# A change to a kernel

A Trainium2 kernel in raw Bass. Each change is traced through the code before it is run; then its result is given, and at the end why.

## The inputs

From the reference program:

~~~python
kernel_name = 'mk_adaln_attn_ffn_d1_seqx_r8_79da38'
~~~

The reference program's inputs, by name, type and shape:

~~~text
x: float32 [8, 128, 512]
itok_Bx16_0_63: int32 [8, 16]
itok_B_207_1644: int32 [8]
itok_B_1_14: int32 [8]
L0_cond_Wq: float32 [4096, 512]
L0_cond_Wk: float32 [1024, 512]
L0_cond_Wv: float32 [1024, 512]
L0_cond_Wo: float32 [512, 4096]
L0_cond_q_norm_w: float32 [128]
L0_cond_k_norm_w: float32 [128]
L0_cond_k_cache: float32 [64, 32, 8, 128]
L0_cond_v_cache: float32 [64, 32, 8, 128]
L0_attn_w_gate: float32 [1376, 512]
L0_attn_w_up: float32 [1376, 512]
L0_attn_w_down: float32 [512, 1376]
L0_cond2_weight: float32 [16, 512, 512]
L0_ffn_packed_w: int32 [131072]
L0_ffn_packed_b: int32 [256]
L0_ffn_scale_w: float32 []
L0_ffn_scale_b: float32 []
~~~

## The kernel

This version passes the check below. Parts that the changes do not touch are left out, as marked.

~~~python
import math
from contextlib import ExitStack
import concourse.bass as bass
from concourse import mybir
F32 = mybir.dt.float32
F32R = mybir.dt.float32r
BF16 = mybir.dt.bfloat16
I32 = mybir.dt.int32
U32 = mybir.dt.uint32
U16 = mybir.dt.uint16
ALU = mybir.AluOpType
ACT = mybir.ActivationFunctionType
P = 128
B, S, DM = 8, 128, 512
D, HQ, HK = 128, 32, 8
REP = HQ // HK
PAGES, PSIZE, NPP = 64, 32, 16
L = NPP * PSIZE
KEYS = L + S
HALF = KEYS // 2
NK = DM // P
NC = L // P
# ... lines 23 to 25 left out
STEPS = HK * B
# ... lines 27 to 29 left out
FI = 1376
# ... lines 31 to 37 left out
W_PIECES = [(slice(0, 2), slice(0, GQ)), (slice(2, NK), slice(0, GQ)), (slice(0, NK), slice(GQ, GW))]
WO_HALVES = [slice(0, REP // 2), slice(REP // 2, REP)]
# ... lines 40 to 43 left out
TOP = 16
GENERAL_LINKS = 1 + 4 * 31 - 1 + 6
# ... lines 46 to 56 stand in the diff
HIDE = 2.0 ** 100
SETUP_POOL = 3
TABLE_GROUPS = [slice(0, FIRST), slice(FIRST, 2 * FIRST), slice(2 * FIRST, B)]
PI_IN = 3.1415925
C_ID, C_INV, C_PART, C_LANE, C_RANK = 0, 128, 192, 193, 194
C_KEY = C_RANK + TOP
C_ALL = C_KEY + L
def live(s):
    return 0 <= s < STEPS
def wait(eng, sem, n):
    if n > 0:
        eng.wait_ge(sem, n)
# ... lines 69 to 76 left out
def adaln_attn_ffn(nc, xt, xn, lens, pages, ids, wqkv, wo, qw, kw, kc, vc, wg, wu, wd, wa, pw, pb, scales,
                   consts, out):
    with ExitStack() as whole:
        def semaphore(name):
            return whole.enter_context(nc.semaphore(name))
        def tensors(stack):
            return lambda name, shape, dt=F32: stack.enter_context(nc.sbuf_tensor(name, shape, dt))
        sb = tensors(whole)
        acc = sb("acc", [P, B, DM])
        cst = sb("cst", [P, C_KEY])
# ... lines 87 to 95 left out
        k_in = [semaphore(f"k_in{n}") for n in range(2)]
        v_in = [semaphore(f"v_in{n}") for n in range(2)]
# ... lines 98 to 101 left out
        wo_hi_done = semaphore("wo_hi_done")
# ... lines 103 to 105 left out
        sines_done = semaphore("sines_done")
        tables_done = [semaphore(f"tables_done{n}") for n in range(2)]
        pool_tables_done = [semaphore(f"pool_tables_done{n}") for n in range(2)]
# ... lines 109 to 112 left out
        idx_ready = semaphore("idx_ready")
# ... lines 114 to 147 left out
        o_projected = semaphore("o_projected")
        acc_added = semaphore("acc_added")
        wg_in = [semaphore(f"wg_in{n}") for n in range(2)]
        wg_hi_done = semaphore("wg_hi_done")
        wg_lo_done = semaphore("wg_lo_done")
        with ExitStack() as phase1:
# ... lines 154 to 159 left out
            def kv_ps(s):
                return value_ps if s < FIRST else proj_ps
# ... lines 162 to 171 stand in the diff
            rest_at = aligned(nc.sbuf_base)
            assert rest_at == weights_at + 4 * NK * FI * 4
            qa = sb("qa", [P, B, D])
            qb = sb("qb", [P, B, D])
            ka = sb("ka", [P, B, D])
            kb = sb("kb", [P, B, D])
# ... lines 178 to 192 left out
            wo_hi = sb("wo_hi", [P, REP, DM], F32R)
# ... lines 194 to 205 left out
            shift = sb("shift", [P, REP])
            sums = sb("sums", [P, REP])
# ... lines 208 to 214 stand in the diff
            by_batch = lambda k: acc[:, k, :].rearrange("p (b f) -> p b f", b=B)
            angle, turns, sines, cosines = (by_batch(k) for k in (0, 1, 5, 6))
# ... lines 217 to 220 left out
            signed = acc[:, 3, :].rearrange("p (n t d) -> p n t d", n=2, t=2)
# ... lines 222 to 228 left out
        wu_hi_done = semaphore("wu_hi_done")
        wu_lo_done = semaphore("wu_lo_done")
# ... lines 231 to 270 left out
        with ExitStack() as phase2:
# ... lines 272 to 276 left out
            def placed(at):
                def place(name, shape, dt=F32, size=4):
# ... lines 279 to 288 left out
            wu_raw, wu_lo = twice(weights_at + 2 * big, "wu", [NK, FI])
            wu_hi = nc.alloc_sbuf_tensor_at("wu_hi", [P, NK, FI], F32R, offset=weights_at + 3 * big)
            rest = [rest_at]
            place = placed(rest)
# ... lines 293 to 327 left out
            HT_JOBS = [FCH[0:4], FCH[4:8], FCH[8:]]
# ... lines 329 to 348 left out
                return (out_pss if n == 1 else turn_pss)[own(i)]
            packed_at = ht_at + NF * S * 4
# ... lines 351 to 360 stand in the diff
                    xt_b = xt.rearrange("p (b k t) -> p b k t", b=B, k=NK)
                    sp.dma_start(cst[:, :], consts[:, 0:C_KEY]).then_inc(const_in, 16)
                    sp.dma_start(lens_i[:, :], lens).then_inc(const_in, 16)
                    sp.dma_start(pages_i[:, :], pages).then_inc(pages_in, 16)
                    sp.dma_start(x_raw[:, 0, :, :], xt_b[:, 0, :, :]).then_inc(x_in[0], 16)
                    for n, (ks, cols) in enumerate(W_PIECES):
                        sp.dma_start(w_raw[:, ks, cols], wqkv[0, :, ks, cols]).then_inc(w0_in[n], 16)
                    sp.dma_start(qkw[:, 0, :], qw).then_inc(table_in, 16)
                    sp.dma_start(qkw[:, 1, :], kw).then_inc(table_in, 16)
                    sp.dma_start(x_raw[:, 1:FIRST, :, :], xt_b[:, 1:FIRST, :, :]).then_inc(x_in[1], 16)
                    sp.dma_start(key_no, consts[:, C_KEY:C_ALL]).then_inc(key_in, 16)
                    sp.dma_start(wo_raw[:, :, :], wo[0]).then_inc(wo_in, 16)
                    sp.dma_start(x_raw[:, FIRST:B, :, :], xt_b[:, FIRST:B, :, :]).then_inc(x_in[2], 16)
                    for g in range(1, HK):
# ... lines 375 to 379 left out
                        sp.dma_start(wo_raw[:, :, :], wo[g]).then_inc(wo_in, 16)
                    sp.dma_start(scl[:, :], scales).then_inc(scales_in, 16)
                    sp.dma_start(ids_sb, ids).then_inc(scales_in, 16)
                    for n in range(len(W_PIECES)):
                        sp.wait_ge(w_lo_done[n], HK)
                    sp.dma_start(wg_raw[:, 0:2, :], wg[:, 0:2, :]).then_inc(wg_in[0], 16)
                    for n in range(len(WO_HALVES)):
                        sp.wait_ge(wo_lo_done[n], HK)
                    sp.wait_ge(kv_projected, STEPS - B + 1)
                    sp.dma_start(wg_raw[:, 2:NK, :], wg[:, 2:NK, :]).then_inc(wg_in[1], 16)
                    sp.wait_ge(kv_projected, STEPS)
                    sp.dma_start(wu_raw[:, :, :], wu).then_inc(wu_in, 16)
                    sp.wait_ge(p_turned[NJ - 1], STEPS - 1)
# ... lines 393 to 400 left out
                    for b in range(B):
# ... lines 402 to 411 left out
                        sp.dma_start(xns[t][:, :], xn[b * S:(b + 1) * S, :]).then_inc(xn_last_in if t else xn_in, 16)
                        if b:
                            sp.wait_ge(res_done, b)
                            sp.dma_start(out[(b - 1) * S:b * S, :], acc[:, b - 1, :]).then_inc(out_done, 16)
                    sp.wait_ge(res_last_done, 1)
                    sp.dma_start(out[(B - 1) * S:B * S, :], acc[:, B - 1, :]).then_inc(out_done, 16)
                    sp.wait_ge(out_done, B * 16)
                @block.gpsimd
                def _(pool):
                    pool.memset(power[:, :], -0.5).then_inc(setup_pool, 1)
                    pool.memset(eps[:, :], D * EPS).then_inc(setup_pool, 1)
# ... lines 423 to 429 stand in the diff
                            wait(pool, sem, n)
# ... lines 431 to 444 stand in the diff
                            hold([(v_lo_done, s - 1)])
# ... lines 446 to 452 stand in the diff
                        pool.tensor_tensor(v_lo[:, b % 2, 0:NC, :], vg[:, b % 2, :, :],
                                           v_hi[:, b % 2, 0:NC, :].bitcast(F32), ALU.subtract)
                        pool.tensor_tensor(v_lo[:, b % 2, NC, :], vn[:, b % 4, :],
                                           v_hi[:, b % 2, NC, :].bitcast(F32), ALU.subtract).then_inc(v_lo_done, 1)
                    def norms(s, b):
                        wait(pool, squares_done, s + 1)
                        pool.tensor_tensor(ss_eps[:, :], ss[:, :], eps[:, :], ALU.add).then_inc(eps_added, 1)
                        wait(pool, eps_added, s + 1)
                        wait(pool, exp_done[REP - 1], s - 1)
                        pool.tensor_tensor(rstd[:, b % 2, :], ss_eps[:, :], power[:, :], ALU.pow)\
                            .then_inc(rstd_done, 1)
                    def step(s, b, g):
                        b1, b2, b3 = (b + 1) % B, (b + 2) % B, (b + 3) % B
                        if live(s + 2):
# ... lines 467 to 478 stand in the diff
                            .then_inc(ct_lo_done, 1)
                    def add_x(i):
# ... lines 481 to 486 left out
                        pool.tensor_tensor(x1s[t][:, :], x1s[t][:, :], xns[t][:, :], ALU.add).then_inc(x1_done, 1)
                    def add_bias(i):
                        t = own(i)
                        wait(pool, x1_done, i + 1)
                        pool.tensor_tensor(xns[t][:, :], x1s[t][:, :], bias[:, :], ALU.add).then_inc(x1b_done, 1)
# ... lines 492 to 496 left out
                    def add_int4(i):
# ... lines 498 to 500 left out
                        pool.tensor_tensor(acc[:, i, :], ys[t][:, :], xns[t][:, :], ALU.add).then_inc(res_done, 1)
# ... lines 502 to 509 left out
                    def add_bias_last():
                        wait(pool, x1_last_done, len(HALVES))
                        pool.tensor_tensor(xns[1][:, :], x1s[1][:, :], bias[:, :], ALU.add).then_inc(x1b_done, 1)
# ... lines 513 to 520 left out
                    def signed_weights():
                        lo, hi = slice(0, D // 2), slice(D // 2, D)
                        pool.wait_ge(table_in, 2 * 16)
                        for n, factor in enumerate((1.0, float(D) ** 0.5)):
                            pool.tensor_scalar(signed[:, n, 0, :], qkw[:, n, :], factor, None, ALU.mult)
# ... lines 526 to 544 stand in the diff
                    gather_k(1, 1, 0)
                    norms(0, 0)
                    gather_v(0, 0)
                    norms(1, 1)
                    gather_k(2, 2, 0)
                    gather_v(1, 1, ahead)
                    split_v(0, 0)
# ... lines 552 to 566 stand in the diff
                    for i in range(1, B - 1):
# ... lines 568 to 570 left out
                def _(pe):
                    def pair(hi, lo, at):
                        return hi[at], lo[at]
                    def project_q(s, b, g, ks):
                        if b == 0 and ks[0] in (0, 2):
                            wait(pe, w_lo_done[ks[0] // 2], g + 1)
# ... lines 577 to 588 left out
                    def project_kv(s, b, g, ks):
                        if ks[0] == 0:
                            if b == 0:
                                wait(pe, w_lo_done[2], g + 1)
                            if s < FIRST:
                                wait(pe, kv_copied, s)
                            else:
                                wait(pe, q_copied, s + 1)
                        for k in ks:
                            last = product3(pe, kv_ps(s)[:, 0:2 * D], (xt_hi[:, b, k, :], xt_lo[:, b, k, :]),
                                            (w_hi[:, k, GQ:GW], w_lo[:, k, GQ:GW]), k == 0, k == NK - 1)
                        if ks[-1] == NK - 1:
                            last.then_inc(kv_projected, 1)
                    def turn_cached_k(s, b):
                        wait(pe, p_lo_done[3], s - 1)
                        wait(pe, k_in[b % 2], (s // 2 + 1) * (NC * 16))
# ... lines 605 to 641 left out
                    def values(s, b, j):
                        if j == 0:
                            wait(pe, v_lo_done, s + 1)
                            if s == 0:
                                wait(pe, kv_copied, FIRST)
# ... lines 647 to 669 left out
                    def step(s, b, g):
                        b1, b2, b3 = (b + 1) % B, (b + 2) % B, (b + 3) % B
                        g3 = g + (b + 3) // B
# ... lines 673 to 686 left out
                        if live(s + 3):
                            project_q(s + 3, b3, g3, (3,))
                        if live(s + 2):
                            turn_cached_k(s + 2, b2)
                        if live(s):
# ... lines 692 to 707 stand in the diff
                            scores(s + 2, (0, 1))
                        if live(s):
                            project_o(s, b, g)
                        if live(s + 2):
# ... lines 712 to 738 left out
                    def front(i):
                        if i < 2:
                            wait(pe, kv_copied, STEPS)
                            wait(pe, acc_added, TAIL)
                            wait(pe, ct_copied, i)
                        elif i == 2:
                            wait(pe, max_done[REP - 1], STEPS)
# ... lines 746 to 755 left out
                    def gate(i, bank, ks=range(NK)):
# ... lines 757 to 761 left out
                        if i == 0:
                            wait(pe, max_done[3 if bank == 2 else 2], STEPS)
                        if i == 1:
                            if bank:
                                wait(pe, p_lo_done[NJ - 1 if bank == 2 else NJ - 2], STEPS)
                            else:
                                wait(pe, acc_added, ALL_ADDED)
                        last = products(i % 2, (wg_hi, wg_lo), bank, ks)
                        if bank == end:
                            last.then_inc(gated, 1)
# ... lines 772 to 778 stand in the diff
                    def turn_h(i, n):
# ... lines 780 to 790 left out
                        to = h_ps(i, n)
# ... lines 792 to 976 left out
                def _(act):
                    def split_w(g, n):
                        ks, cols = W_PIECES[n]
                        if g == 0:
                            act.wait_ge(w0_in[n], 16)
                        else:
                            wait(act, w_in, g * 16)
                        if n < 2:
                            wait(act, q_chunks, g * (B * Q_CALLS) - (0 if n else Q_CALLS - 1))
# ... lines 986 to 995 stand in the diff
                        wait(act, squares_done, s)
                        act.activation(qk[:, 0:REP, :].rearrange("p h d -> p (h d)"), proj_ps[:, :], ACT.Copy)\
                            .then_inc(q_copied, 1)
                    def copy_kv(s, b):
# ... lines 1000 to 1002 left out
                        act.activation(vn[:, b % 4, :], kv_ps(s)[:, D:2 * D], ACT.Copy).then_inc(kv_copied, 1)
                    def split_v(s, b):
                        wait(act, v_in[b % 2], (s // 2 + 1) * (NC * 16))
                        wait(act, kv_copied, s + 1)
                        act.activation(v_hi[:, b % 2, 0:NC, :], vg[:, b % 2, :, :], ACT.Copy)
                        act.activation(v_hi[:, b % 2, NC, :], vn[:, b % 4, :], ACT.Copy).then_inc(v_hi_done, 1)
# ... lines 1009 to 1015 left out
                    def split_cached_k(s):
                        wait(act, kc_turned, s + 1)
                        act.activation(kt_hi[:, 0:L], turn_ps[0][:, :], ACT.Copy).then_inc(kc_hi_done, 1)
                    def split_q(s):
                        wait(act, q_turned, s + 1)
                        act.activation(qt_hi[:, :], turn_ps[1][:, :], ACT.Copy).then_inc(q_hi_done, 1)
                    def split_new_k(s):
                        wait(act, kn_turned, s + 1)
                        act.activation(kt_hi[:, L:KEYS], turn_ps[0][:, 0:P], ACT.Copy).then_inc(kn_hi_done, 1)
                    def exps(s, b, heads):
                        if heads[0] == 0:
                            wait(act, recip_done, s)
                        for h in heads:
                            wait(act, shift_done[h], s + 1)
                            row = probs[:, b % 2, h, :]
                            act.activation(row, row, ACT.Exp, bias=shift[:, h:h + 1],
                                           scale=rstd[:, b % 2, h:h + 1], accum_out=sums[:, h:h + 1])\
                                .then_inc(exp_done[h], 1)
                    def split_probs(s, b, j):
                        wait(act, p_turned[j], s + 1)
                        act.activation(pt_hi[:, (b + j) % 2, :], turn_ps[1 - j % 2][:, :], ACT.Copy)\
                            .then_inc(p_hi_done[j], 1)
                    def split_o(s):
                        wait(act, valued, s + 1)
                        act.activation(ot_hi[:, :], value_ps[:, :], ACT.Copy).then_inc(o_hi_done, 1)
# ... lines 1041 to 1062 stand in the diff
                            split_up(2)
                        if live(s):
# ... lines 1065 to 1070 stand in the diff
                            front(0)
                        if live(s + 2):
# ... lines 1073 to 1082 stand in the diff
                            front(1)
                        if s == TAIL + 1:
# ... lines 1085 to 1094 stand in the diff
                            split_x(s + 5)
# ... lines 1096 to 1103 stand in the diff
                            exps(s + 2, b2, (0,))
                        split_gate(s)
                        if s == TAIL:
                            split_up(0)
                            split_up(1)
# ... lines 1109 to 1115 stand in the diff
                            act.activation(wg_hi[:, k, :], wg_raw[:, k, :], ACT.Copy).then_inc(wg_hi_done, 1)
                    def split_up(k):
                        act.wait_ge(wu_in, 16)
                        if k > 1:
                            act.wait_ge(max_done[REP - 1], STEPS)
                        act.activation(wu_hi[:, k, :], wu_raw[:, k, :], ACT.Copy).then_inc(wu_hi_done, 1)
                    def split_x(b):
                        act.wait_ge(x_in[0 if b == 0 else 1 if b < FIRST else 2], 16)
                        act.activation(xt_hi[:, b, :, :], x_raw[:, b, :, :], ACT.Copy).then_inc(xt_hi_done, 1)
# ... lines 1125 to 1164 left out
                    def front(i):
                        wait(act, c_turned, i + 1)
                        wait(act, ct_lo_done, i)
                        act.activation(c_sb[:, :], front_ps[i][:, :], ACT.Copy).then_inc(ct_copied, 1)
# ... lines 1169 to 1178 left out
                    def copy_h(i, n):
                        t = own(i)
                        job, c, to = HT_JOBS[n], 4 * n, h_ps(i, n)
# ... lines 1182 to 1231 left out
                    def copy_y_last(half):
                        wait(act, adapted, B + half)
                        at = HALVES[half]
                        act.activation(ys[1][:, at], adapted_last_ps[half], ACT.Copy).then_inc(y_copied, 1)
                    def round_y_last(half):
                        wait(act, y_turned, B + half)
                        at = HALVES[half]
                        act.activation(yt_his[1][:, at], turn_last_ps[half], ACT.Copy).then_inc(yt_hi_done, 1)
# ... lines 1240 to 1267 left out
                def _(dve):
# ... lines 1269 to 1273 left out
                    def split_w(g, n):
                        ks, cols = W_PIECES[n]
                        wait(dve, w_hi_done[n], g + 1)
                        dve.tensor_tensor(w_lo[:, ks, cols], w_raw[:, ks, cols], w_hi[:, ks, cols].bitcast(F32),
# ... lines 1278 to 1284 stand in the diff
                        return table.unsqueeze(1).broadcast_to((P, REP, table.shape[-1]))
                    lo, hi = slice(0, D // 2), slice(D // 2, D)
                    def rotate_q(s, b):
                        if s < B:
# ... lines 1289 to 1295 stand in the diff
                        q = qk[:, 0:REP, :]
                        dve.tensor_tensor(rot_q[:, b % 2, :, :], q, over_heads(qa[:, b, :]), ALU.mult)
                        dve.tensor_tensor(rot_b[:, 0:REP, lo], q[:, :, hi], over_heads(qb[:, b, lo]), ALU.mult)
                        dve.tensor_tensor(rot_b[:, 0:REP, hi], q[:, :, lo], over_heads(qb[:, b, hi]), ALU.mult)\
                            .then_inc(ropeq_parts, 1)
                    def add_q(s, b):
                        wait(dve, ropeq_parts, s + 1)
                        dve.tensor_tensor(rot_q[:, b % 2, :, :], rot_q[:, b % 2, :, :], rot_b[:, 0:REP, :], ALU.add)\
                            .then_inc(ropeq_done, 1)
                    def rotate_k(s, b):
                        if s < B:
# ... lines 1307 to 1313 stand in the diff
                        k, norm = qk[:, REP, :], rstd[:, b % 2, REP:REP + 1]
                        dve.scalar_tensor_tensor(rot_k[:, :], k, norm, ka[:, b, :], ALU.mult, ALU.mult)
                        dve.scalar_tensor_tensor(rot_b[:, REP, lo], k[:, hi], norm, kb[:, b, lo], ALU.mult, ALU.mult)
# ... lines 1317 to 1329 left out
                    def split_new_k(s):
                        wait(dve, kn_hi_done, s + 1)
                        dve.tensor_tensor(kt_lo[:, L:KEYS], turn_ps[0][:, 0:P], kt_hi[:, L:KEYS].bitcast(F32),
                                          ALU.subtract).then_inc(kn_lo_done, 1)
                    def maxima(s, b, heads):
# ... lines 1335 to 1339 left out
                        for h in heads:
# ... lines 1341 to 1346 left out
                            dve.tensor_tensor_reduce(
# ... lines 1348 to 1350 left out
                                1.0, -3e38, ALU.subtract, ALU.max, row_max[:, h:h + 1]).then_inc(max_done[h], 1)
# ... lines 1352 to 1355 left out
                    def normalise(s, b, heads):
                        if heads[0] == 0:
                            wait(dve, exp_done[REP - 1], s + 1)
                            dve.reciprocal(recips[:, :], sums[:, :]).then_inc(recip_done, 1)
                            wait(dve, recip_done, s + 1)
                        for h in heads:
                            row = probs[:, b % 2, h, :]
                            last = dve.tensor_scalar(row, row, recips[:, h:h + 1], None, ALU.mult)
                        if h == REP - 1:
                            last.then_inc(probs_done, 1)
                    def split_probs(s, b, j):
                        wait(dve, p_hi_done[j], s + 1)
                        at = (b + j) % 2
                        dve.tensor_tensor(pt_lo[:, at, :], turn_ps[1 - j % 2][:, :], pt_hi[:, at, :].bitcast(F32),
                                          ALU.subtract).then_inc(p_lo_done[j], 1)
                    def split_o(s):
                        wait(dve, o_hi_done, s + 1)
                        dve.tensor_tensor(ot_lo[:, :], value_ps[:, :], ot_hi[:, :].bitcast(F32), ALU.subtract)\
# ... lines 1374 to 1379 stand in the diff
                            added = dve.tensor_tensor(acc[:, b, :], acc[:, b, :], proj_ps[:, :], ALU.add)
                        added.then_inc(acc_added, 1)
                    def tables(n, group):
                        bs = TABLE_GROUPS[group]
                        if group == 0:
                            dve.wait_ge(table_in, 2 * 16)
                            dve.wait_ge(sines_done, 1)
                        ta, tb, factor = ((qa, qb, 1.0), (ka, kb, float(D) ** 0.5))[n]
                        w_of = lambda half: qkw[:, n, half].unsqueeze(1).broadcast_to((P, bs.stop - bs.start, D // 2))
                        dve.scalar_tensor_tensor(ta[:, bs, lo], cosines[:, bs, :], factor, w_of(lo), ALU.mult, ALU.mult)
                        dve.scalar_tensor_tensor(ta[:, bs, hi], cosines[:, bs, :], factor, w_of(hi), ALU.mult, ALU.mult)
                        dve.scalar_tensor_tensor(tb[:, bs, lo], sines[:, bs, :], -factor, w_of(hi), ALU.mult, ALU.mult)
                        dve.scalar_tensor_tensor(tb[:, bs, hi], sines[:, bs, :], factor, w_of(lo), ALU.mult, ALU.mult)\
                            .then_inc(tables_done[n], 1)
                    def split_x(b):
                        dve.wait_ge(xt_hi_done, b + 1)
                        dve.tensor_tensor(xt_lo[:, b, :, :], x_raw[:, b, :, :], xt_hi[:, b, :, :].bitcast(F32),
                                          ALU.subtract).then_inc(xt_lo_done, 1)
# ... lines 1398 to 1422 left out
                    def setup_left(s):
                        if s < B - 4:
                            split_x(s + 4)
# ... lines 1426 to 1433 stand in the diff
                        split_probs(s, b, 4)
                        normalise(s + 1, b1, (2,))
                        split_gate(s, 0)
                        split_cached_k(s + 2)
# ... lines 1438 to 1475 stand in the diff
                        split_probs(s, b, 1)
                        split_probs(s, b, 2)
                        normalise(s + 1, b1, range(REP))
                        split_probs(s, b, 3)
                        split_probs(s, b, 4)
# ... lines 1481 to 1528 stand in the diff
                        add_up(s, b)
                    def second_late_step(s, b):
                        split_probs(s, b, 1)
# ... lines 1532 to 1536 left out
                        split_probs(s, b, 4)
                        unpack(0)
                        split_o(s)
# ... lines 1540 to 1550 stand in the diff
                                last.then_inc(wg_lo_done, 1)
# ... lines 1552 to 1701 left out
                    shape = (P, B, D // 2)
# ... lines 1703 to 1793 left out
~~~

## The check

Each version is built for the chip and then run in the instruction-level simulator with its race detector on. The run must end, and the outputs must be finite and agree with the reference within bounds. A version can fail by a data race, a semaphore race, a deadlock, NaN or inf, wrong values, a read of memory that it has not written, or a refusal by the build. The simulator fills memory that was never written with NaN and refuses most reads of bytes that still belong to an earlier tile.

## Change 1, to the kernel above

~~~diff
--- before.py
+++ after.py
@@ -46,11 +46,11 @@
 MEDIAN_OF_MEAN = 0.8453
 STEP_SIZES = (650.0, 900.0, 1200.0)
 AIM = 7.5
-WU_ON_DVE = (2, 3)
-WG_AT = {STEPS - 7: 0, STEPS - 6: 3, STEPS - 5: 1, STEPS - 4: 2}
+WG_HI_AT = {STEPS - 10: 0, STEPS - 8: 1, STEPS - 7: 2, STEPS - 6: 3}
+WG_LO_AT = {STEPS - 9: (0, 1), STEPS - 7: (2, None), STEPS - 6: (3, 4), STEPS - 5: (5, None), STEPS - 4: (6, 7)}
 ALL_ADDED = STEPS
 TAIL = STEPS - 3
-WG_FREE = {0: STEPS - 4, 3: STEPS - 4, 1: STEPS - 1, 2: STEPS}
+WG_FREE = (STEPS - 6, STEPS - 4, STEPS - 3, STEPS - 2)
 FIRST = 3
 SINES_READY = 12
 FILLED = 6
@@ -162,10 +162,10 @@
             weights_at = aligned(nc.sbuf_base)
             w_raw = sb("w_raw", [P, NK, GW])
             wo_raw = sb("wo_raw", [P, REP, DM])
-            xt_hi = sb("xt_hi", [P, B, NK, S], F32R)
             xt_at = aligned(nc.sbuf_base)
-            xt_lo = sb("xt_lo", [P, B, NK, S], F32R)
-            x_raw = nc.alloc_sbuf_tensor_at("x_raw", [P, B, NK, S], F32, offset=xt_at)
+            xt_parts = sb("xt_parts", [P, B, 2, NK, S], F32R)
+            x_places = nc.alloc_sbuf_tensor_at("x_places", [P, B, 2, NK, S], F32, offset=xt_at)
+            xt_hi, xt_lo, x_raw = xt_parts[:, :, 0], xt_parts[:, :, 1], x_places[:, :, 1]
             w_hi = sb("w_hi", [P, NK, GW], F32R)
             w_lo = sb("w_lo", [P, NK, GW], F32R)
             mask = sb("mask", [P, B, KEYS], BF16)
@@ -208,7 +208,7 @@
             recips = sb("recips", [P, REP])
             lens_i = sb("lens_i", [P, B], I32)
             pages_i = sb("pages_i", [P, B * NC], I32)
-            idx = sb("idx", [P, B * NC], U32)
+            idx = sb("idx", [P, 2, B * NC], U32)
             pos = sb("pos", [P, B])
             lens_f = sb("lens_f", [P, B])
             phase1_end = aligned(nc.sbuf_base)
@@ -351,10 +351,6 @@
             pw_sb = nc.alloc_sbuf_tensor_at("pw_sb", [P, 2, DM], I32, offset=packed_at)[:, :, :]
             pb_sb = ht[:, 0:2, :].rearrange("p c t -> p (c t)").bitcast(I32)
             front_ps = [proj_ps] * 2 + [turn2_ps] * (B - 2)
-            def split_up(eng, k):
-                eng.wait_ge(wu_hi_done, k + 1)
-                eng.tensor_tensor(wu_lo[:, k, :], wu_raw[:, k, :], wu_hi[:, k, :].bitcast(F32), ALU.subtract)\
-                    .then_inc(wu_lo_done, 1)
             with nc.Block() as block:
                 @block.sync
                 def _(sp):
@@ -423,7 +419,7 @@
                     pool.memset(mask[:, :, L:KEYS], 0.0).then_inc(setup_pool, 1)
                     pool.wait_ge(const_in, 2 * 16)
                     pool.wait_ge(pages_in, 16)
-                    pool.tensor_scalar(idx[:, :], pages_i[:, :], float(PSIZE * HK), cst[:, C_LANE:C_LANE + 1],
+                    pool.tensor_scalar(idx[:, 0, :], pages_i[:, :], float(PSIZE * HK), cst[:, C_LANE:C_LANE + 1],
                                        ALU.mult, ALU.add).then_inc(idx_ready, 1)
                     def hold(waits):
                         for sem, n in waits:
@@ -431,14 +427,15 @@
                         pool.sem_inc(held, 1)
                     def gather_k(s, b, g, chunks=range(NC)):
                         if b == 0 and g > 0:
-                            hold([(place, s // 2 * (NC * 16)) for place in k_in + v_in])
-                            pool.tensor_scalar(idx[:, :], idx[:, :], 1.0, None, ALU.add).then_inc(idx_ready, 1)
+                            hold([(place, (s - B) // 2 * (NC * 16)) for place in k_in + v_in])
+                            pool.tensor_scalar(idx[:, g % 2, :], idx[:, (g - 1) % 2, :], 1.0, None, ALU.add)\
+                                .then_inc(idx_ready, 1)
                         if chunks[0] == 0:
                             hold([(idx_ready, g + 1), (kc_turned, s if s >= FIRST else s - 1)])
                         for c in chunks:
                             pool.indirect_dma_start(
                                 kg[:, b % 2, c, :], None, kc,
-                                bass.IndirectOffsetOnAxis(ap=idx[:, b * NC + c:b * NC + c + 1], axis=0))\
+                                bass.IndirectOffsetOnAxis(ap=idx[:, s // B % 2, b * NC + c:b * NC + c + 1], axis=0))\
                                 .then_inc(k_in[b % 2], 16)
                     def gather_v(s, b, chunks=range(NC)):
                         if chunks[0] == 0:
@@ -446,7 +443,7 @@
                         for c in chunks:
                             pool.indirect_dma_start(
                                 vg[:, b % 2, c, :], None, vc,
-                                bass.IndirectOffsetOnAxis(ap=idx[:, b * NC + c:b * NC + c + 1], axis=0))\
+                                bass.IndirectOffsetOnAxis(ap=idx[:, s // B % 2, b * NC + c:b * NC + c + 1], axis=0))\
                                 .then_inc(v_in[b % 2], 16)
                     def split_v(s, b):
                         wait(pool, v_hi_done, s + 1)
@@ -467,12 +464,15 @@
                             gather_v(s + 2, b2)
                         if live(s + 3):
                             gather_k(s + 3, b3, g + (b + 3) // B)
-                            norms(s + 3, b3)
+                        if s < 4:
+                            table(s // 2, 2, s % 2)
                         if s == STEPS - 3:
                             for i in range(2):
                                 front(i)
                         if live(s + 1):
                             split_v(s + 1, b1)
+                        if live(s + 3):
+                            norms(s + 3, b3)
                     def front(i):
                         wait(pool, ct_hi_done, i + 1)
                         pool.tensor_tensor(ct_lo[i % 2][:, :], c_sb[:, :], ct_hi[i % 2][:, :].bitcast(F32), ALU.subtract)\
@@ -526,19 +526,17 @@
                             pool.tensor_scalar(signed[:, n, 1, lo], qkw[:, n, hi], -factor, None, ALU.mult)
                             pool.tensor_scalar(signed[:, n, 1, hi], qkw[:, n, lo], factor, None, ALU.mult)\
                                 .then_inc(signed_done, 1)
-                    def tables(n, group):
+                    def table(n, group, part):
                         bs = TABLE_GROUPS[group]
                         shape = (P, bs.stop - bs.start, 2, D // 2)
                         pool.wait_ge(signed_done, 2)
                         pool.wait_ge(sines_done, 1)
-                        for part, angles in enumerate((cosines, sines)):
-                            to = ((qa, qb), (ka, kb))[n][part]
-                            last = pool.tensor_tensor(
-                                to[:, bs, :].rearrange("p b (h f) -> p b h f", h=2),
-                                angles[:, bs, :].unsqueeze(2).broadcast_to(shape),
-                                signed[:, n, part, :].rearrange("p (h f) -> p h f", h=2).unsqueeze(1).broadcast_to(shape),
-                                ALU.mult)
-                        last.then_inc(pool_tables_done[n], 1)
+                        to = ((qa, qb), (ka, kb))[n][part]
+                        pool.tensor_tensor(
+                            to[:, bs, :].rearrange("p b (h f) -> p b h f", h=2),
+                            (cosines, sines)[part][:, bs, :].unsqueeze(2).broadcast_to(shape),
+                            signed[:, n, part, :].rearrange("p (h f) -> p h f", h=2).unsqueeze(1).broadcast_to(shape),
+                            ALU.mult).then_inc(pool_tables_done[n], 1)
                     pool.wait_ge(setup_pool, SETUP_POOL)
                     ahead, behind = range(0, NC // 2), range(NC // 2, NC)
                     gather_k(0, 0, 0)
@@ -552,15 +550,10 @@
                     norms(2, 2)
                     gather_v(1, 1, behind)
                     signed_weights()
-                    tables(1, 1)
+                    table(1, 1, 0)
+                    table(1, 1, 1)
                     for s in range(STEPS):
                         step(s, s % B, s // B)
-                        if s in (0, 1):
-                            tables(1 - s, 2)
-                        if s == STEPS - 3:
-                            for k in range(NK):
-                                if k not in WU_ON_DVE:
-                                    split_up(pool, k)
                     pool.drain()
                     front(2)
                     pool.wait_ge(unpacked, UNPACKED)
@@ -692,16 +685,16 @@
                             values(s, b, 3)
                         if live(s + 2):
                             turn_q(s + 2, b2)
+                        if live(s + 3):
+                            project_kv(s + 3, b3, g3, (0,))
                         if live(s):
                             values(s, b, 4)
-                        if live(s + 3):
-                            project_kv(s + 3, b3, g3, (0, 1))
                         if s == TAIL:
                             front(1)
                         if live(s + 2):
                             turn_new_k(s + 2)
                         if live(s + 3):
-                            project_kv(s + 3, b3, g3, (2, 3))
+                            project_kv(s + 3, b3, g3, (1, 2, 3))
                         if live(s + 1):
                             turn_probs(s + 1, b1, 0)
                         if live(s + 2):
@@ -772,7 +765,8 @@
                     def up(i, bank, ks=range(NK)):
                         if bank == 0 and ks[0] == 0:
                             wait(pe, silu_done, i + 1)
-                            wait(pe, wu_lo_done, NK)
+                        if i == 0 and bank == 0:
+                            wait(pe, wu_lo_done, ks[-1] + 1)
                         last = products(i % 2, (wu_hi, wu_lo), bank, ks)
                         if bank == LAST_BANK:
                             last.then_inc(upped, 1)
@@ -986,10 +980,11 @@
                         else:
                             wait(act, kv_projected, g * B)
                         act.activation(w_hi[:, ks, cols], w_raw[:, ks, cols], ACT.Copy).then_inc(w_hi_done[n], 1)
-                    def split_wo(g):
+                    def split_wo(g, n):
+                        hs = WO_HALVES[n]
                         wait(act, wo_in, (g + 1) * 16)
                         wait(act, o_projected, g * B)
-                        act.activation(wo_hi[:, :, :], wo_raw[:, :, :], ACT.Copy).then_inc(wo_hi_done, 1)
+                        act.activation(wo_hi[:, hs, :], wo_raw[:, hs, :], ACT.Copy).then_inc(wo_hi_done, 1)
                     def copy_q(s):
                         wait(act, q_chunks, (s + 1) * Q_CALLS)
                         wait(act, ropeq_done, s)
@@ -1041,22 +1036,18 @@
                     def step(s, b, g):
                         b1, b2, b3 = (b + 1) % B, (b + 2) % B, (b + 3) % B
                         next_w = b == B - 4 and live(s + 4)
+                        if b == 0:
+                            split_wo(g, 0)
+                            split_wo(g, 1)
                         if live(s + 1):
                             exps(s + 1, b1, (1,))
                         if live(s):
                             split_probs(s, b, 1)
-                        if live(s + 1):
-                            exps(s + 1, b1, (2,))
-                        if live(s):
                             split_probs(s, b, 2)
                         if live(s + 1):
-                            exps(s + 1, b1, (3,))
+                            exps(s + 1, b1, (2, 3))
                         if s == TAIL + 1:
                             act.activation(warm[:, :], cst[:, C_PART:C_PART + 1], ACT.Silu)
-                        if next_w:
-                            split_w(g + 1, 0)
-                        if b == 0:
-                            split_wo(g)
                         if live(s):
                             split_probs(s, b, 3)
                         if s == TAIL + 1:
@@ -1065,6 +1056,8 @@
                             split_probs(s, b, 4)
                         if s == TAIL + 1:
                             split_up(3)
+                        if next_w:
+                            split_w(g + 1, 0)
                         if live(s + 3):
                             copy_q(s + 3)
                         if s == TAIL:
@@ -1073,10 +1066,9 @@
                             split_cached_k(s + 2)
                         if live(s + 2):
                             split_q(s + 2)
+                            split_new_k(s + 2)
                         if live(s):
                             split_o(s)
-                        if live(s + 2):
-                            split_new_k(s + 2)
                         if live(s + 3):
                             copy_kv(s + 3, b3)
                         if s == TAIL:
@@ -1085,10 +1077,12 @@
                             silu(0)
                         if s == TAIL + 2:
                             front(2)
+                        if live(s + 1):
+                            split_probs(s + 1, b1, 0)
                         if next_w:
                             split_w(g + 1, 1)
                         if live(s + 1):
-                            split_probs(s + 1, b1, 0)
+                            split_v(s + 1, b1)
                         if live(s + 3):
                             squares(s + 3)
                         if s < B - 5:
@@ -1096,8 +1090,6 @@
                             hide_keys(s + 4)
                         if s == B - 5:
                             hide_keys(B - 1)
-                        if live(s + 1):
-                            split_v(s + 1, b1)
                         if next_w:
                             split_w(g + 1, 2)
                         if live(s + 2):
@@ -1109,7 +1101,7 @@
                         if s == TAIL + 1:
                             magnitudes(0)
                     def split_gate(s):
-                        k = WG_AT.get(s)
+                        k = WG_HI_AT.get(s)
                         if k is not None:
                             act.wait_ge(wg_in[k // 2], 16)
                             act.wait_ge(kv_projected, WG_FREE[k])
@@ -1278,7 +1270,7 @@
                                           ALU.subtract).then_inc(w_lo_done[n], 1)
                     def split_wo(g, n):
                         hs = WO_HALVES[n]
-                        wait(dve, wo_hi_done, g + 1)
+                        wait(dve, wo_hi_done, g * len(WO_HALVES) + n + 1)
                         dve.tensor_tensor(wo_lo[:, hs, :], wo_raw[:, hs, :], wo_hi[:, hs, :].bitcast(F32), ALU.subtract)\
                             .then_inc(wo_lo_done[n], 1)
                     def over_heads(table):
@@ -1289,7 +1281,7 @@
                             if s < 2 * FIRST:
                                 dve.wait_ge(tables_done[0], s // FIRST + 1)
                             else:
-                                dve.wait_ge(pool_tables_done[0], 1)
+                                dve.wait_ge(pool_tables_done[0], 2)
                         wait(dve, q_copied, s + 1)
                         wait(dve, ropeq_done, s)
                         wait(dve, q_turned, s - 1)
@@ -1307,7 +1299,7 @@
                             if s < FIRST:
                                 dve.wait_ge(tables_done[1], 1)
                             else:
-                                dve.wait_ge(pool_tables_done[1], s // FIRST)
+                                dve.wait_ge(pool_tables_done[1], s // FIRST * 2)
                         wait(dve, kn_turned, s)
                         wait(dve, kv_copied, s + 1)
                         wait(dve, rstd_done, s + 1)
@@ -1374,6 +1366,8 @@
                             .then_inc(o_lo_done, 1)
                     def add_up(s, b):
                         wait(dve, o_projected, s + 1)
+                        if s == 3:
+                            dve.wait_ge(pool_tables_done[1], 2 * 2)
                         if s < B:
                             added = dve.tensor_copy(acc[:, b, :], proj_ps[:, :])
                         else:
@@ -1426,8 +1420,8 @@
                     def step(s, b):
                         b1, b2, b3 = (b + 1) % B, (b + 2) % B, (b + 3) % B
                         split_probs(s, b, 1)
+                        rotate_k(s + 2, b2)
                         split_probs(s, b, 2)
-                        rotate_k(s + 2, b2)
                         normalise(s + 1, b1, (0,))
                         split_probs(s, b, 3)
                         normalise(s + 1, b1, (1,))
@@ -1438,38 +1432,41 @@
                         normalise(s + 1, b1, (3,))
                         split_q(s + 2)
                         split_new_k(s + 2)
-                        split_o(s)
                         if live(s + 3):
                             rotate_q(s + 3, b3)
-                        maxima(s + 2, b2, (0,))
+                        split_o(s)
+                        maxima(s + 2, b2, (0, 1))
+                        split_probs(s + 1, b1, 0)
                         if live(s + 3):
                             add_q(s + 3, b3)
-                        split_probs(s + 1, b1, 0)
-                        maxima(s + 2, b2, (1,))
                         split_gate(s, 1)
                         add_up(s, b)
                         setup_left(s)
                         maxima(s + 2, b2, (2, 3))
                     def step_with_wo(s, g):
-                        rotate_k(s + 2, 2)
+                        split_wo(g, 0)
                         split_probs(s, 0, 1)
                         split_probs(s, 0, 2)
-                        normalise(s + 1, 1, range(REP))
+                        rotate_k(s + 2, 2)
+                        normalise(s + 1, 1, (0,))
                         split_probs(s, 0, 3)
+                        normalise(s + 1, 1, (1,))
                         split_probs(s, 0, 4)
-                        rotate_q(s + 3, 3)
+                        normalise(s + 1, 1, (2,))
                         split_cached_k(s + 2)
+                        normalise(s + 1, 1, (3,))
                         split_q(s + 2)
                         split_new_k(s + 2)
-                        split_wo(g, 0)
+                        split_wo(g, 1)
                         split_o(s)
-                        split_wo(g, 1)
                         maxima(s + 2, 2, (0, 1))
                         split_probs(s + 1, 1, 0)
+                        rotate_q(s + 3, 3)
                         add_up(s, 0)
+                        setup_left(s)
+                        maxima(s + 2, 2, (2,))
                         add_q(s + 3, 3)
-                        setup_left(s)
-                        maxima(s + 2, 2, (2, 3))
+                        maxima(s + 2, 2, (3,))
                     def step_with_first_w(s, b, g):
                         b1, b2, b3 = b + 1, b + 2, b + 3
                         rotate_k(s + 2, b2)
@@ -1481,48 +1478,54 @@
                         split_w(g + 1, 0)
                         split_cached_k(s + 2)
                         split_q(s + 2)
-                        split_o(s)
                         split_new_k(s + 2)
                         rotate_q(s + 3, b3)
+                        split_o(s)
                         maxima(s + 2, b2, (0,))
                         split_w(g + 1, 1)
+                        maxima(s + 2, b2, (1,))
                         split_probs(s + 1, b1, 0)
-                        maxima(s + 2, b2, (1,))
                         add_up(s, b)
+                        maxima(s + 2, b2, (2,))
                         add_q(s + 3, b3)
-                        maxima(s + 2, b2, (2, 3))
+                        maxima(s + 2, b2, (3,))
                     def step_with_last_w(s, b, g):
                         b1, b2, b3 = b + 1, b + 2, (b + 3) % B
                         split_probs(s, b, 1)
+                        split_probs(s, b, 2)
+                        split_w(g + 1, 2)
+                        normalise(s + 1, b1, (0, 1))
+                        split_probs(s, b, 3)
+                        normalise(s + 1, b1, (2,))
+                        split_probs(s, b, 4)
                         rotate_k(s + 2, b2)
-                        split_probs(s, b, 2)
-                        normalise(s + 1, b1, (0, 1, 2))
-                        split_probs(s, b, 3)
-                        split_probs(s, b, 4)
-                        split_w(g + 1, 2)
                         split_cached_k(s + 2)
+                        normalise(s + 1, b1, (3,))
                         split_q(s + 2)
-                        normalise(s + 1, b1, (3,))
                         split_new_k(s + 2)
                         split_o(s)
                         rotate_q(s + 3, b3)
-                        maxima(s + 2, b2, (0,))
+                        add_q(s + 3, b3)
+                        maxima(s + 2, b2, (0, 1))
+                        add_up(s, b)
                         split_probs(s + 1, b1, 0)
-                        maxima(s + 2, b2, (1,))
-                        add_q(s + 3, b3)
-                        add_up(s, b)
                         maxima(s + 2, b2, (2, 3))
+                    def split_up(k):
+                        dve.wait_ge(wu_hi_done, k + 1)
+                        dve.tensor_tensor(wu_lo[:, k, :], wu_raw[:, k, :], wu_hi[:, k, :].bitcast(F32), ALU.subtract)\
+                            .then_inc(wu_lo_done, 1)
                     def first_late_step(s, b):
                         split_probs(s, b, 1)
                         split_probs(s, b, 2)
-                        normalise(s + 1, b + 1, (0,))
+                        normalise(s + 1, b + 1, (0, 1))
                         split_probs(s, b, 3)
-                        normalise(s + 1, b + 1, (1,))
+                        split_up(0)
                         split_probs(s, b, 4)
+                        split_up(1)
                         normalise(s + 1, b + 1, (2, 3))
                         split_o(s)
-                        for k in WU_ON_DVE:
-                            split_up(dve, k)
+                        split_up(2)
+                        split_up(3)
                         dve.memset(many[:, :], 0.0).then_inc(cleared, 1)
                         dve.wait_ge(cleared, 1)
                         split_probs(s + 1, b + 1, 0)
@@ -1540,11 +1543,12 @@
                         times_up(0)
                         pick_near(0)
                         add_up(s, b)
-                    def split_gate(s, half):
-                        k = WG_AT.get(s - 1)
-                        if k is not None:
+                    def split_gate(s, slot):
+                        piece = WG_LO_AT.get(s, (None, None))[slot]
+                        if piece is not None:
+                            k, half = piece // 2, piece % 2
                             at = slice(half * (FI // 2), (half + 1) * (FI // 2))
-                            dve.wait_ge(wg_hi_done, s - min(WG_AT))
+                            dve.wait_ge(wg_hi_done, k + 1)
                             last = dve.tensor_tensor(wg_lo[:, k, at], wg_raw[:, k, at], wg_hi[:, k, at].bitcast(F32),
                                                      ALU.subtract)
                             if half:
~~~

### Trace

1. The diff in order.
 - Constants: `WG_AT` becomes `WG_HI_AT`/`WG_LO_AT`, `WG_FREE` is retabled, `WU_ON_DVE` goes.
 - `xt_hi`, `xt_lo`, `x_raw` become interleaved views of `xt_parts`/`x_places`.
 - `idx` gets two slots; both gathers and the hold of `gather_k` change.
 - The Pool `split_up` goes; all of `wu_lo` moves to DVE.
 - Pool `tables` becomes `table` per part, run in steps 0 to 3; `norms` moves behind `split_v`; counts on `pool_tables_done` double; `add_up` gains a wait.
 - PE: `project_kv` pieces become (0) before `values(s, b, 4)` and (1,2,3) after `turn_new_k`; `up` waits per k.
 - ACT: `split_wo` in halves at the head of the step; exps, `split_w`, `split_new_k`, `split_v` and `split_probs(s + 1, b1, 0)` move.
 - DVE: the step variants are reordered; `split_gate` follows a slot table.

2. Layout. GQ is 512 and GW is 768, so from `weights_at`: `w_raw` 0..12288, `wo_raw` ..20480, `xt_parts` 8·2·4·128·4 = 32768 bytes ..53248, `w_hi` ..65536, `w_lo` ..77824, `mask` 8·640·2 ..88064. The printed assert wants 4·4·1376·4 = 88064. It holds. `idx` grows by 128 bytes, too little to weigh.

3. Does `x_places` cover live `xt_hi` bytes? `x_raw` is `x_places[:, :, 1]` and `xt_lo` is `xt_parts[:, :, 1]`: same offsets, so DVE subtracts in place as an equal-address elementwise op. The DMAs write only part 1; ACT writes part 0, and `split_x` waits `x_in` first. Part 0 is never read before that, because DVE waits `xt_hi_done`.

4. Does `wg_hi` land on batches still being projected? The phase 2 lines for it are left out, but `wu_raw` at 2·big and `wu_hi` at 3·big, with big = 22016, put `wg_raw` at 0 and `wg_hi` at 22016. Each batch is 4096 bytes from 20480.
 - k=0, 22016..27520: batches 0,1; batch 1 last projects at step 57, count 58 = STEPS-6.
 - k=1, ..33024: up to batch 3, count 60 = STEPS-4.
 - k=2, ..38528: up to batch 4, count 61 = STEPS-3.
 - k=3, ..44032: up to batch 5, count 62 = STEPS-2.
 These equal `WG_FREE`. The Q chunks of a batch precede its KV on PE, and the Trainium skill says matmuls start and complete in program order. `wg_raw[2:4]` reaches 22016, inside batch 0, and SP waits `kv_projected` 57. `wu_raw` waits 64.

5. Can ACT hang in `split_gate`? At s=54 it needs 58; PE projects s+3=57 in that step and `copy_kv` already waited for it. s=56 needs 60, s=57 needs 61, s=58 needs 62: all produced in the same step, before. `wg_in[1]` is needed at s=57; the last `wo_lo` is made at step 56. DVE: s=55 takes pieces 0,1 with `wg_hi_done` 1 (ACT at 54); s=57 piece 2 needs 2 (ACT 56); s=58 piece 4 needs 3 (ACT 57); s=60 pieces 6,7 need 4 (ACT 58). Four increments of `wg_lo_done` in all; the waits inside `gate` are left out.

6. `idx`. Can group g overwrite indices still being read? For g=1 the hold waits 0 and slot 1 is fresh. For g=2, s=16: `(16-8)//2*64` = 256 on each semaphore, four gathers of group 0 per parity. Could a group 1 gather fill that count? Gather s is held on `kc_turned`, whose PE producer waited for gather s-2; the V gathers are held on `v_lo_done` s-1. So one gather of each semaphore is in flight, and 256 means the first four landed. Group 7, s=56, waits 24·64 for groups up to 5: the same shape. The read of the other slot follows an earlier `idx_ready` hold. `s // B % 2` picks the slot that g wrote, in V as in K.

7. Tables. Pool increments `pool_tables_done[1]` twice in setup, then at steps 2 and 3; `[0]` at steps 0 and 1. `rotate_q(6)` waits 2; `rotate_k(3..5)` waits 2, `rotate_k(6..7)` waits 4. Sources: `signed` is acc batch 3, sines 5, cosines 6. Does `add_up(3)` overwrite `signed` under table(1,2,1)? It now waits 4, the last table. Could that wait hang? Pool reaches it after `gather_k(6)`, which wants `kc_turned` 6, from `turn_cached_k(5)` in PE step 3, needing DVE `split_probs(3, 3)`, ahead of `add_up`. It closes.

8. `norms` after `split_v`. Pool `split_v(s+1)` needs `v_hi_done`, and ACT now does `split_v` before `squares`, so Pool follows ACT's order. `rotate_k(s+2)` needs `rstd_done` s+3, from Pool step s-1. No cycle.

9. PE `project_kv(s+3, (0,))` before `values(s, b, 4)` waits `q_copied`. ACT `copy_q(s+3)` follows `split_probs(s, b, 4)` and `split_w(g+1, 0)`; the latter wants `w_in` and Q chunks issued earlier on PE. `proj_ps` and `value_ps` are different tensors, so the open accumulation is not cleared by `values`. At b=5 KV also waits `w_lo_done[2]`: DVE does `split_w(g+1, 2)` after `split_probs(s, b, 2)`, and ACT rounded it at the end of the b=4 step.

10. Split of w at b=4. DVE waits `w_hi_done[0]` after its `split_probs` 4, as printed; ACT produces it after its own 4. `split_w(1)` on ACT now follows `split_probs(s+1, b1, 0)`, while DVE waits for it before its own `split_probs(s+1, b1, 0)`. Does the ACT side need that DVE op? It needs only `p_turned[0]`, from probs normalised and turn banks emptied earlier. No cycle.

11. `split_wo`. ACT makes 2 increments per group; DVE waits `2g+n+1`. ACT's head of step 8g waits `o_projected` 8g, produced by PE in step 8g-1 without any ACT work of step 8g. DVE writes `wo_lo` after that same wait.

12. Suspicion: DVE `split_up(0)` stands between `split_probs` 3 and 4; ACT `split_up(0)` runs at the end of step TAIL=61. If `first_late_step` were step 61, ACT `split_o` would wait for DVE. It has no `rotate_k(s+2)` and no `maxima(s+2)` but does `normalise(s+1)`, so s is 62. Then pieces 0,1 are ready, 2 comes after ACT's `split_probs` 3, and 3 after its 4; `max_done` 64 was reached in step 61. In `up`, bank 0 of i=0 waits `ks[-1]+1`, and DVE makes k in order 0..3.

13. Remaining reorder on DVE: `add_q` waits `ropeq_parts`, which also covers the same-engine read-after-write warning; `add_up` in `step_with_last_w` precedes `split_probs(s+1, b1, 0)`, but `project_o` needs `split_o`, already issued, and not that `split_probs`.

14. Nothing found fails. The riskiest new access is ACT writing `wg_hi` over the interleaved x batches; `act.wait_ge(kv_projected, WG_FREE[k])` closes it with exact counts. The forecast is a pass, with doubt left in omitted waits.

Verdict before the run: it passes the check (chance of passing: 80 in 100).

### Result

The version passed the check. It also gave the right result on a Trainium2 chip.

## Why change 1 passed

A near version failed with a data race:

~~~text
RaceCondition: Single-core race (core 0)
WRITE(acc) without proper synchronization with prior op READ(acc) which is Pool instruction #93, but this WRITE is only synchronized with Pool instructions through #84.
Prior Instruction I-599 :  PL TensorTensor wait:S[sines_done]>=1 out=[dt.float32@kb_set+768:[[1024, 128], [1, 256]]] in=[dt.float32@acc_set+2944:[[4096, 128], [64, 2], [0, 2], [1, 64]], dt.float32@acc_set+1920:[[4096, 128], [0, 2], [1, 128]]] op=AluOpType.mult  update:S[pool_tables_done1]++1
Current Instruction I-16375 : DVE TensorCopy wait:S[o_projected]>=4 out=[dt.float32@acc_set+1536:[[4096, 128], [1, 512]]] in=[dt.float32@proj_ps_set:[[512, 128], [1, 512]]]  update:S[acc_added]++1
~~~

From that version to this one:

~~~diff
--- before.py
+++ after.py
@@ -1367,4 +1367,6 @@
                     def add_up(s, b):
                         wait(dve, o_projected, s + 1)
+                        if s == 3:
+                            dve.wait_ge(pool_tables_done[1], 2 * 2)
                         if s < B:
                             added = dve.tensor_copy(acc[:, b, :], proj_ps[:, :])
~~~

The easiest place to break is `signed`, a view of `acc[:, 3, :]`, which `add_up` overwrites at s=3. The change runs the last Pool table, `table(1, 2, 1)`, in Pool step 3 (`table(s // 2, 2, s % 2)` for s < 4).

Before, `tables(1 - s, 2)` ended in step 1. DVE's `rotate_q` for step 6 waits on `pool_tables_done[0]` ahead of `add_up` at s=3, and that covered both of those tables. Now that wait, raised to 2, covers only steps 0 and 1. `rotate_k` for step 5 waits for `rstd_done` 6, from Pool step 2. `rotate_k` for step 6, which waits for 4, comes in DVE step 4, too late.

So the added `dve.wait_ge(pool_tables_done[1], 2 * 2)` is the protection. The count is exact: two increments in setup, one each in steps 2 and 3.

The near version lacks just this wait. Its message pairs I-599, reading `acc_set+1920` (1536+384, `signed[:, 1, 1, :]`) and writing `kb_set+768` (batch 6), with I-16375 writing `acc_set+1536`, batch 3, on `o_projected` 4. DVE was ordered only through Pool #84, likely the step 2 `norms`; the read is #93. The deciding rule, in message and code, is that a write must wait for the other engine's last read.

The trace in hindsight. Step 7 decided it: it asked whether `add_up(3)` overwrites `signed` under `table(1,2,1)`, closed it with the wait for 4, and checked that the wait cannot hang. Step 14 named `wg_hi` as the riskiest access; the near run shows a failure at `signed` instead.

Steps 4 (the phase 2 places of `wg_raw` and `wg_hi`), 5 (the waits inside `gate`) and 9 (`proj_ps` and `value_ps` as separate tensors) leaned on left-out lines. The pass settles those doubts for this version in the simulator, and the chip run gave the right result.

To carry over. When reads of a borrowed buffer are moved to a later step, recount which wait orders the buffer's next writer on another engine behind the last of those reads; a wait that covered the old place may stop short of the new one.
